# A change to a kernel

A Trainium2 kernel in raw Bass for eight cores. Each change is traced through the code before it is run; then its result is given, and at the end why.

## The inputs

From the reference program:

~~~python
kernel_name = 'mk_flamingo_gated_d1_seqx_r8_4e82dc'
~~~

The reference program's inputs, by name, type and shape, before any split over the cores:

~~~text
x: float32 [128, 64, 128]
ctx_1024: float32 [128, 64, 128]
mask_BxS2_bf1: bool [128, 64]
g_xattn: float32 [1]
g_ffn: float32 [1]
L0_xattn_gm: float32 [128]
L0_xattn_bm: float32 [128]
L0_xattn_gl: float32 [128]
L0_xattn_bl: float32 [128]
L0_xattn_Wq: float32 [128, 1024]
L0_xattn_Wk: float32 [128, 1024]
L0_xattn_Wv: float32 [128, 1024]
L0_xattn_Wo: float32 [1024, 128]
L0_ffn_U1: float32 [128, 32]
L0_ffn_V1: float32 [32, 512]
L0_ffn_b1: float32 [512]
L0_ffn_U2: float32 [512, 32]
L0_ffn_V2: float32 [32, 128]
L0_ffn_b2: float32 [128]
~~~

## The kernel

This version passes the check below. Parts that the changes do not touch are left out, as marked.

~~~python
from contextlib import ExitStack
import numpy as np
import concourse.bass as bass
from concourse import mybir
F32 = mybir.dt.float32
F32R = mybir.dt.float32r
BF16 = mybir.dt.bfloat16
U8 = mybir.dt.uint8
ALU = mybir.AluOpType
ACT = mybir.ActivationFunctionType
AX_X = mybir.AxisListType.X
NCORES = 8
# ... lines 13 to 20 stand in the diff
GAMMA, BETA, B2 = 0, 1, 2
def flamingo_gated_block(
    nc: bass.Bass,
    kv_in: bass.AP,
# ... lines 25 to 37 left out
):
    NG, _, GB, D = kv_in.shape
    NB = NG * GB
    F = mask.shape[1] // NB
    Q = P - F
    KV = F + Q
    NC = 2 * wqT.shape[2]
# ... lines 45 to 53 left out
    N_COLS, N_ROWS = cols.shape[1], rows.shape[1]
# ... lines 55 to 59 left out
    with ExitStack() as stack:
        def sb(name, shape, dt=F32):
            return stack.enter_context(nc.sbuf_tensor(name, shape, dt))
        def sem(name):
            return stack.enter_context(nc.semaphore(name))
        w_qk = sb("w_qk", [P, 2, NC, D])
        w_vo = sb("w_vo", [P, 2, NC, D])
        raw = sb("raw", [P, NB, D])
# ... lines 68 to 71 left out
        kvT = sb("kvT", [P, 2, GB, KV])
# ... lines 73 to 92 left out
        col = sb("col", [P, N_COLS])
        row = sb("row", [P, N_ROWS, D])
        b2_gated = sb("b2_gated", [P, D])
        mask_u8 = sb("mask_u8", [P, NB, F], U8)
# ... lines 97 to 123 left out
        b_sum = (raw[:, NB // 2:NB // 2 + 4, :], raw[:, NB // 2 + 4:NB // 2 + 8, :], kv[:, 1, :, :], kvT[:, 0, :, :])
        u_last = tT[:, 0, :, :, :].rearrange("p b h q -> p (b h q)").rearrange("p (h b q) -> p h b q", h=H, b=GB)
# ... lines 126 to 133 stand in the diff
        def in_pair(i):
            first = tiles_of(i)[0] % TG
            return min(i, NG - 1) % 2, slice(first, first + len(tiles_of(i)))
        def by_head(bank):
            return bank[:, :].rearrange("p (c d) -> p c d", d=D)
        bank = [stack.enter_context(nc.psum_tensor(f"bank{n}", [P, 512], F32)) for n in range(8)]
# ... lines 140 to 143 left out
        KVT_BANKS = [t_bank, tr_bank[0], y_bank, t_bank]
# ... lines 145 to 151 left out
        raw_in = [sem(f"raw_in{n}") for n in range(3)]
        wqk_in = [sem(f"wqk_in{n}") for n in range(2)]
        wvo_in = sem("wvo_in")
        cols_in = sem("cols_in")
        rows_in = sem("rows_in")
        mask_in = sem("mask_in")
# ... lines 158 to 170 left out
        z_done = sem("z_done")
        kv_scaled = sem("kv_scaled")
        kv_done = sem("kv_done")
        kv_hi_done = sem("kv_hi_done")
# ... lines 175 to 180 stand in the diff
        a_hi_done = sem("a_hi_done")
        a_lo_done = sem("a_lo_done")
# ... lines 183 to 231 left out
        block = stack.enter_context(nc.Block())
        @block.sync
# ... lines 234 to 246 stand in the diff
                         kv_in[2:NG].rearrange("g p b d -> p g b d")).then_inc(raw_in[2], 16)
            sp.wait_ge(fold_a, 4)
            for dst, src in ((u1_sb[:, :], u1), (v1_sb, v1), (u2_sb[:, :, :], u2), (v2_sb[:, :], v2)):
                sp.dma_start(dst, src).then_inc(ffn_w_in, 16)
            sp.wait_ge(u_done, 2 * FIRST)
            sp.dma_start(x1[:, :, :], x_in).then_inc(x_in_done, 16)
            for i in range(NG + 1):
                tiles = slice(tiles_of(i)[0], tiles_of(i)[-1] + 1)
                sp.wait_ge(fin_done, i + 1)
                sp.dma_start(out[:, tiles, :], fin[:, tiles, :]).then_inc(stored, 16)
            sp.wait_ge(stored, 16 * (NG + 1))
        @block.tensor
        def _(pe):
# ... lines 260 to 263 left out
            def fold(dst, n, j, left, right):
                c, rows_of = 4 * (n // 2) + j, slice(DH * (n % 2), DH * (n % 2 + 1))
# ... lines 266 to 274 stand in the diff
                    pe.wait_ge(b_lo_done, 4)
# ... lines 276 to 281 stand in the diff
                for n in range(2):
                    h = 2 * p + n
                    mm = split3(dst[:, n * GT:(n + 1) * GT], a_hi[:, h, :], a_lo[:, h, :],
                                latT_hi[:, g % 2, :, :].rearrange("p b q -> p (b q)"),
                                latT_lo[:, g % 2, :, :].rearrange("p b q -> p (b q)"))
                return mm
# ... lines 288 to 295 stand in the diff
                    pe.wait_ge(t0_out_act if p % 2 == 0 else t0_out_dve, (p - 4) // 2 + 1)
                t_pair(T0_BANKS[p % 4], 0, p).then_inc(t0_done, 1)
            def scores(s, h):
                g, k = s // GB, s % GB
                if g == 0:
                    if k == 0:
                        pe.wait_ge(t0_out_act, 2 if h == 0 else len(T0_ON_ACT))
                        pe.wait_ge(t0_out_dve, 2 if h == 0 else NC - len(T0_ON_ACT))
                elif k == 0 and h == 0:
                    pe.wait_ge(t_out, NC * g)
# ... lines 306 to 312 left out
            def t_beside(g, p):
                if p == 0:
# ... lines 315 to 317 left out
                    elif g == 2:
                        pe.wait_ge(t_out, NC)
                    else:
                        pe.wait_ge(kvT_out, 2 * g + 2)
                else:
                    pe.wait_ge(t_out, NC * (g - 1) + p)
# ... lines 324 to 326 left out
            def u_half(s, h):
# ... lines 328 to 342 left out
            def p_transposes(s, h):
# ... lines 344 to 350 left out
            def y_quarter(g, c):
# ... lines 352 to 364 left out
            def y_transposes(g):
# ... lines 366 to 384 left out
            def x_transposes(i):
# ... lines 386 to 396 left out
            def r_product(g):
# ... lines 398 to 403 left out
            def h_half(g, n):
# ... lines 405 to 438 left out
            def b_fold(m):
# ... lines 440 to 442 left out
                else:
                    pe.wait_ge(b_lo_done, 2)
                    pe.wait_ge(t0_out_dve, NC - len(T0_ON_ACT))
# ... lines 446 to 450 left out
            def a_fold(m):
                pe.wait_ge(wqk_in[m], 32)
                for j in range(4):
                    for n in (2 * m, 2 * m + 1):
                        mm = fold(FOLD_A[n], n, j, w_qk[:, 0, :, :], w_qk[:, 1, :, :])
                        if j == 3:
                            mm.then_inc(fold_a, 1)
            def keep_warm(n):
# ... lines 459 to 469 stand in the diff
            t_first(3)
            t_first(4)
            t_first(5)
            scores(0, 0)
# ... lines 474 to 626 stand in the diff
            x_transposes(3)
            s_product(0)
            h_half(1, 1)
            r_product(2)
            x_transposes(4)
# ... lines 632 to 645 left out
        def _(act):
            def kvT_rows(g):
                return KVT_BANKS[g][:, :].rearrange("p (b f) -> p b f", b=GB)
            def latents(g):
                e = g % 2
                wait(act, scores_done, 2 * GB * (g - 1))
                if g == 0:
                    act.wait_ge(cols_in, 16)
# ... lines 654 to 664 stand in the diff
            def t_to_sbuf(src, e, p):
                return act.activation(tT[:, e, :, 2 * p:2 * p + 2, :].rearrange("p b h q -> p h b q"),
                                      src[:, :].rearrange("p (h b q) -> p h b q", h=2, b=GB), ACT.Copy)
            def t_first(p):
                act.wait_ge(t0_done, p + 1)
                t_to_sbuf(T0_BANKS[p % 4], 0, p).then_inc(t0_out_act, 1)
            def t_beside(g, p):
                if p == 0:
                    wait(act, scores_done, 2 * GB * (g - 1))
                act.wait_ge(t_done, NC * (g - 1) + p + 1)
                t_to_sbuf(t_bank, g % 2, p).then_inc(t_out, 1)
            def exp_half(s, h):
# ... lines 677 to 679 left out
                for n in range(HB):
                    c = HB * h + n
                    mm = act.activation(probs[:, e, c, :], sc_bank[h][:, n * P:(n + 1) * P], ACT.Exp,
                                        bias=neg_max[:, e, c:c + 1], accum_out=sums[:, e, c:c + 1])
                mm.then_inc(exp_done, 1)
            def pt_hi_half(s, h):
                wait(act, u_done, 2 * (s - 1) + h + 1)
                act.wait_ge(pT_done, 2 * s + h + 1)
                act.activation(pt_hi[:, h * W2:(h + 1) * W2], tr_bank[h][:, :], ACT.Copy).then_inc(pT_hi_done, 1)
            def u_hi_half(s, h):
# ... lines 690 to 697 left out
            def y_to_sbuf(g):
                act.wait_ge(y_done, g + 1)
                wait(act, y_nat, g)
                act.activation(yT[:, :], y_bank[:, 0:GT], ACT.Copy).then_inc(yT_out, 1)
            def b_hi_part(n):
                act.wait_ge(fold_b, n + 1)
                act.activation(of_unit(b_hi, n), by_head(FOLD_B[n]), ACT.Copy).then_inc(b_hi_done, 1)
            def xT_hi_part(i):
                e, t = in_pair(i)
                cols_of = slice(t.start * P, t.stop * P)
                act.wait_ge(xT_done, i + 1)
                act.activation(xT_hi[:, e, cols_of], XT_BANKS[i][:, cols_of], ACT.Copy).then_inc(xT_hi_done, 1)
# ... lines 710 to 715 left out
            def gates():
                act.wait_ge(cols_in, 16)
                act.activation(tanh_g[:, :], col[:, G_XATTN:G_FFN + 1], ACT.Tanh).then_inc(gates_done, 1)
            def load_gelu_table():
                act.activation(gelu_table[:, :], tanh_g[:, 0:1], ACT.Gelu_apprx_tanh)
            def gelu_chunk(g, c):
# ... lines 722 to 724 left out
                    wait(act, s_done, g - 1)
# ... lines 726 to 743 stand in the diff
            t_first(5)
            t_first(6)
            exp_half(0, 0)
            b_hi_part(0)
            b_hi_part(1)
# ... lines 749 to 770 stand in the diff
            latents(2)
# ... lines 772 to 895 stand in the diff
            gelu_chunk(2, 1)
            gelu_chunk(2, 2)
            gelu_chunk(2, 3)
            gelu_chunk(3, 0)
            gelu_chunk(3, 1)
# ... lines 901 to 903 left out
        def _(dve):
            def statistics(g):
                dve.wait_ge(raw_in[RAW_OF[g]], 32 if g == 0 else 16)
                for b in range(GB):
                    mm = dve.bn_stats(kv_st[:, g % 2, b, :], raw[:, GB * g + b, :])
                mm.then_inc(ln_stats, 1)
            def mean_var(g):
                dve.wait_ge(ln_stats, g + 1)
                for b in range(GB):
                    mm = dve.bn_aggr(kv_mv[:, g % 2, b, :], kv_st[:, g % 2, b, :])
                mm.then_inc(ln_mean_var, 1)
            def variance(g):
                dve.wait_ge(ln_mean_var, g + 1)
                dve.tensor_scalar(kv_w[:, g % 2, :], kv_mv[:, g % 2, :, 1], var_mul[:, 0:1], var_add[:, 0:1],
                                  ALU.mult, ALU.add).then_inc(ln_var, 1)
            def standardise(g):
                e = g % 2
                dve.wait_ge(ln_rstd, g + 1)
# ... lines 922 to 930 stand in the diff
                dve.wait_ge(a_hi_done, n + 1)
                dve.scalar_tensor_tensor(of_unit(a_lo, n), by_head(FOLD_A[n]), SCALE, of_unit(a_hi, n).bitcast(F32),
                                         ALU.mult, ALU.subtract).then_inc(a_lo_done, 1)
            def b_lo_part(n):
                dve.wait_ge(b_hi_done, n + 1)
                dve.tensor_tensor(of_unit(b_lo, n), by_head(FOLD_B[n]), of_unit(b_hi, n).bitcast(F32),
                                  ALU.subtract).then_inc(b_lo_done, 1)
            def t_first(p):
# ... lines 939 to 942 left out
            def mask_half(s, h):
# ... lines 944 to 947 left out
                dve.tensor_tensor(v, v, mask_add[:, s, :].unsqueeze(1).to_broadcast([P, HB, F]),
                                  ALU.add).then_inc(masked, 1)
            def max_half(s, h):
# ... lines 951 to 954 left out
            def rsum_half(s, h):
                dve.wait_ge(exp_done, 2 * s + h + 1)
                half = slice(HB * h, HB * (h + 1))
                dve.reciprocal(rsum[:, s % 2, half], sums[:, s % 2, half]).then_inc(rsum_done, 1)
            def pt_half(s, h):
                wait(dve, u_done, 2 * (s - 1) + h + 1)
                dve.wait_ge(pT_done, 2 * s + h + 1)
                dve.tensor_copy(pt_first[:, h * W2:(h + 1) * W2], tr_bank[h][:, :]).then_inc(pT_lo_done, 1)
            def pt_lo_half(s, h):
# ... lines 964 to 967 left out
            def u_lo_half(s, h):
# ... lines 969 to 972 left out
            def add_attention(i):
# ... lines 974 to 990 left out
            def x1_mean(i):
# ... lines 992 to 996 left out
            def x1_variance(i):
                e, t = in_pair(i)
                dve.wait_ge(x1_mean_var, i + 1)
                dve.tensor_scalar(x1_w[:, e, t], x1_mv[:, e, t, 1], EPS, None, ALU.add).then_inc(x1_var, 1)
            def x1_normalised(i):
# ... lines 1002 to 1007 left out
            def xT_lo_part(i):
# ... lines 1009 to 1013 left out
            def ffn_lo():
# ... lines 1015 to 1019 left out
            def r_lo_part(g):
                dve.wait_ge(r_hi_done, g + 1)
                dve.tensor_tensor(r_stack[r_mid, g % 2, :], XT_BANKS[g][r_mid, GT:2 * GT],
                                  r_stack[r_mid, g % 2, :].bitcast(F32), ALU.subtract).then_inc(r_lo_done, 1)
# ... lines 1024 to 1029 left out
            def finish(i):
# ... lines 1031 to 1035 left out
                dve.scalar_tensor_tensor(fin[:, tiles, :], o.rearrange("p (t d) -> p t d", d=D), tanh_g[:, 1:2],
                                         x1_b2[:, tiles, :], ALU.mult, ALU.add).then_inc(fin_done, 1)
# ... lines 1038 to 1040 left out
            dve.memset(var_add[0:F, :], EPS)
            dve.memset(var_add[F:P, :], EPS * EPS).then_inc(var_consts, 1)
            dve.wait_ge(var_consts, 1)
            statistics(0)
# ... lines 1045 to 1052 stand in the diff
            t_first(1)
            t_first(3)
            statistics(1)
            mean_var(1)
# ... lines 1057 to 1242 stand in the diff
            x1_statistics(2)
# ... lines 1244 to 1252 stand in the diff
            x1_statistics(4)
            x1_mean(4)
            x1_variance(4)
            xT_lo_part(2)
# ... lines 1257 to 1272 left out
        def _(pool):
            def norm_half(s, h):
                pool.wait_ge(rsum_done, 2 * s + h + 1)
                v = probs[:, s % 2, HB * h:HB * (h + 1), :]
                pool.tensor_tensor(v, v, rsum[:, s % 2, HB * h:HB * (h + 1)].unsqueeze(2).to_broadcast([P, HB, KV]),
                                   ALU.mult).then_inc(probs_done, 1)
            def scale_rows(g):
                if g == 0:
                    pool.wait_ge(rows_in, 16)
                pool.wait_ge(z_done, g + 1)
# ... lines 1283 to 1286 left out
                pool.tensor_tensor(kv[:, g % 2, :, :], raw[:, GB * g:GB * (g + 1), :],
                                   row[:, GAMMA:GAMMA + 1, :].to_broadcast([P, GB, D]), ALU.mult).then_inc(kv_scaled, 1)
            def shift_rows(g):
                pool.wait_ge(kv_scaled, g + 1)
                pool.tensor_tensor(kv[:, g % 2, :, :], kv[:, g % 2, :, :],
                                   row[:, BETA:BETA + 1, :].to_broadcast([P, GB, D]), ALU.add).then_inc(kv_done, 1)
            def rows_hi(g):
                pool.wait_ge(kv_done, g + 1)
                wait(pool, u_done, 2 * GB * (g - 1))
                pool.tensor_copy(kv_hi[:, g % 2, :, :], kv[:, g % 2, :, :]).then_inc(kv_hi_done, 1)
            def rows_lo(g):
                pool.wait_ge(kv_hi_done, g + 1)
                pool.tensor_tensor(kv_lo[:, g % 2, :, :], kv[:, g % 2, :, :], kv_hi[:, g % 2, :, :].bitcast(F32),
                                   ALU.subtract).then_inc(kv_lo_done, 1)
            def x1_with_b2(g):
# ... lines 1302 to 1305 left out
                pool.tensor_tensor(x1_b2[:, tiles, :], x1[:, tiles, :],
                                   b2_gated[:, :].unsqueeze(1).to_broadcast([P, TG, D]), ALU.add).then_inc(x1_b2_done, 1)
            def rstd(g):
                if g == 0:
                    pool.wait_ge(half_done, 1)
                pool.wait_ge(ln_var, g + 1)
                pool.tensor_tensor(kv_r[:, g % 2, :], kv_w[:, g % 2, :], minus_half[:, :], ALU.pow).then_inc(ln_rstd, 1)
            def mask_rows():
                pool.wait_ge(mask_in, 16)
                pool.tensor_scalar(mask_add[:, :, :].rearrange("p b f -> p (b f)"),
                                   mask_u8[:, :, :].rearrange("p b f -> p (b f)"), -1.0, MASKED, ALU.add,
                                   ALU.mult).then_inc(mask_done, 1)
            def b2_gate():
                pool.wait_ge(gates_done, 1)
                pool.wait_ge(rows_in, 16)
                pool.tensor_scalar(b2_gated[:, :], row[:, B2, :], tanh_g[:, 1:2], None, ALU.mult).then_inc(b2_done, 1)
            def ffn_hi():
                pool.wait_ge(ffn_w_in, 64)
                pool.tensor_copy(u1_hi[:, :], u1_sb[:, :])
                pool.tensor_copy(v1_stack[:, :], v1_sb).then_inc(ffn_hi_done, 1)
            def x1_scale(i):
                e, t = in_pair(i)
                pool.wait_ge(x1_var, i + 1)
                pool.tensor_tensor(x1_r[:, e, t], x1_w[:, e, t], minus_half[:, t], ALU.pow).then_inc(x1_rstd, 1)
            def b_sum_part(n):
                heads = slice(4 * n, 4 * (n + 1))
                if n == 0:
                    pool.wait_ge(kvT_done, NG)
# ... lines 1334 to 1339 left out
                pool.tensor_tensor(b_sum[n], b_hi[:, heads, :].bitcast(F32), b_lo[:, heads, :].bitcast(F32),
                                   ALU.add).then_inc(b_sum_done, 1)
# ... lines 1342 to 1344 left out
            pool.affine_select(out=ident[:, :], in_=ident[:, :], compare_op=ALU.not_equal, fill=1.0, base=0,
# ... lines 1346 to 1415 stand in the diff
           L0_xattn_Wq, L0_xattn_Wk, L0_xattn_Wv, L0_xattn_Wo, L0_ffn_U1, L0_ffn_V1, L0_ffn_b1, L0_ffn_U2,
# ... lines 1417 to 1419 left out
    x, ctx, mask = np.asarray(x), np.asarray(ctx_1024), np.asarray(mask_BxS2_bf1)
    B, Q, D = x.shape
# ... lines 1422 to 1428 stand in the diff
        return np.broadcast_to(np.asarray(v).reshape(1, -1), (n, np.asarray(v).size))
    cols = np.concatenate([np.asarray(v).reshape(-1, P).T for v in (L0_xattn_gm, L0_xattn_bm, L0_xattn_gl, L0_xattn_bl)]
                          + [down(g_xattn), down(g_ffn), np.asarray(L0_ffn_b1).reshape(-1, P).T], axis=1)
    rows = np.stack([np.concatenate([down(L0_xattn_gm, F), down(L0_xattn_gl, Q)]),
                     np.concatenate([down(L0_xattn_bm, F), down(L0_xattn_bl, Q)]), down(L0_ffn_b2)], axis=1)
    u1, u2 = np.asarray(L0_ffn_U1), np.asarray(L0_ffn_U2)
    shared = {
# ... lines 1436 to 1438 left out
        "u1": np.tile(u1, (1, THIRDS)), "v1": np.tile(np.asarray(L0_ffn_V1), (THIRDS, 1)),
        "u2": np.ascontiguousarray(u2.reshape(-1, P, u2.shape[1]).transpose(1, 0, 2)),
        "v2": np.tile(np.asarray(L0_ffn_V2), (u2.shape[0] // P, 1)),
# ... lines 1442 to 1459 left out
~~~

## The check

Each version is built for the chip and then run in the instruction-level simulator with its race detector on. The run must end, and the outputs must be finite and agree with the reference within bounds. A version can fail by a data race, a semaphore race, a deadlock, NaN or inf, wrong values, a read of memory that it has not written, or a refusal by the build. The simulator fills memory that was never written with NaN and refuses most reads of bytes that still belong to an earlier tile.

## Change 1, to the kernel above

~~~diff
--- before.py
+++ after.py
@@ -13,8 +13,8 @@
 P = 128
 EPS = 1e-5
 MASKED = 3.0e38
-WARMING = 18
-KEPT_WARM = 3
+WARMING = 13
+KEPT_WARM = 2
 THIRDS = 3
 FIRST = 1
 GM, BM, GL, BL, G_XATTN, G_FFN, B1 = 0, 1, 2, 3, 4, 5, 6
@@ -126,8 +126,7 @@
         s_sb = kv[:, 0, :, :].rearrange("p (e t) d -> p e (t d)", e=2)
         r_mid, r_end = slice(RANK, 2 * RANK), slice(2 * RANK, R3)
         def of_unit(tile, n):
-            m = n // 2
-            return tile[:, :, :].rearrange("p (c e) d -> p e c d", e=2)[:, n % 2, 4 * m:4 * m + 4, :]
+            return tile[:, 4 * n:4 * (n + 1), :]
         def tiles_of(i):
             first = TG * i if i < NG - 1 else TG * (NG - 1) + i - (NG - 1)
             return range(first, first + (TG if i < NG - 1 else 1))
@@ -175,6 +174,8 @@
         kv_lo_done = sem("kv_lo_done")
         kvT_done = sem("kvT_done")
         kvT_out = sem("kvT_out")
+        kvT_first = sem("kvT_first")
+        z_first = sem("z_first")
         latT_hi_done = sem("latT_hi_done")
         latT_lo_done = sem("latT_lo_done")
         fold_a = sem("fold_a")
@@ -234,13 +235,11 @@
         def _(sp):
             sp.dma_start(raw[0:DH, 0:GB, :], kv_in[0, 0:DH, :, :]).then_inc(raw_in[0], 16)
             for n in range(2):
-                pairs = slice(NC // 2 * n, NC // 2 * (n + 1))
-                sp.dma_start(w_qk[:, 1, pairs, :], wkT[n]).then_inc(wqk_in[n], 16)
+                sp.dma_start(w_qk[:, 1, NC // 2 * n:NC // 2 * (n + 1), :], wkT[n]).then_inc(wqk_in[n], 16)
             sp.wait_ge(wqk_in[0], 32)
-            sp.dma_start(mask_u8[:, :, :].rearrange("p b f -> p (b f)"),
-                         mask).then_inc(mask_in, 16)
+            sp.dma_start(raw[:, GB:2 * GB, :], kv_in[1]).then_inc(raw_in[1], 16)
+            sp.dma_start(mask_u8[:, :, :].rearrange("p b f -> p (b f)"), mask).then_inc(mask_in, 16)
             sp.dma_start(row[:, :, :], rows).then_inc(rows_in, 16)
-            sp.dma_start(raw[:, GB:2 * GB, :], kv_in[1]).then_inc(raw_in[1], 16)
             for i, w in enumerate((wvT, wo)):
                 sp.dma_start(w_vo[:, i, :, :], w).then_inc(wvo_in, 16)
             sp.dma_start(raw[:, 2 * GB:NB, :].rearrange("p (g b) d -> p g b d", b=GB),
@@ -266,9 +265,10 @@
                 return pe.matmul(dst[:, j * P:(j + 1) * P], left[rows_of, c, :], right[rows_of, c, :],
                                  start=True, stop=True)
             def kv_transposes(g):
-                pe.wait_ge(z_done, g + 1)
                 if g == 0:
                     pe.wait_ge(ident_done, 1)
+                else:
+                    pe.wait_ge(z_done, g + 1)
                 if g == 1:
                     pe.wait_ge(a_lo_done, 3)
                 elif g == 2:
@@ -276,6 +276,10 @@
                 elif g == 3:
                     pe.wait_ge(t_out, NC * (g - 1))
                 for b in range(GB):
+                    if g == 0 and b < GB - 1:
+                        pe.wait_ge(z_first, b + 1)
+                    elif g == 0:
+                        pe.wait_ge(z_done, 1)
                     mm = pe.transpose(KVT_BANKS[g][:, b * P:(b + 1) * P], raw[:, GB * g + b, :], ident[:, :])
                 mm.then_inc(kvT_done, 1)
             def t_pair(dst, g, p):
@@ -288,8 +292,8 @@
             def t_first(p):
                 if p == 0:
                     pe.wait_ge(latT_lo_done, 1)
-                if p % 4 == 0:
-                    pe.wait_ge(a_lo_done, p // 2 + 2)
+                if p % 2 == 0:
+                    pe.wait_ge(a_lo_done, p // 2 + 1)
                 if p == 2:
                     pe.wait_ge(kvT_out, 2)
                 elif p >= 4:
@@ -459,11 +463,11 @@
                 for _ in range(n):
                     pe.matmul(y_bank[:, :], ones[:, 0:P], ones[:, :], start=True, stop=True)
             pe.wait_ge(ones_done, 1)
-            keep_warm(18)
+            keep_warm(WARMING)
+            a_fold(0)
             kv_transposes(0)
-            a_fold(0)
+            keep_warm(2)
             a_fold(1)
-            keep_warm(3)
             t_first(0)
             t_first(1)
             t_first(2)
@@ -474,153 +478,153 @@
             t_first(6)
             t_first(7)
             b_fold(0)
+            scores(0, 1)
             kv_transposes(1)
-            scores(0, 1)
             scores(1, 0)
             b_fold(1)
+            p_transposes(0, 0)
             t_beside(1, 0)
-            p_transposes(0, 0)
             scores(1, 1)
             t_beside(1, 1)
-            p_transposes(0, 1)
+            u_half(0, 0)
             scores(2, 0)
             t_beside(1, 2)
-            u_half(0, 0)
+            p_transposes(0, 1)
             scores(2, 1)
             t_beside(1, 3)
-            u_half(0, 1)
+            p_transposes(1, 0)
             scores(3, 0)
             t_beside(1, 4)
-            p_transposes(1, 0)
+            u_half(0, 1)
+            t_beside(1, 5)
             p_transposes(1, 1)
-            t_beside(1, 5)
+            kv_transposes(2)
             scores(3, 1)
+            t_beside(1, 6)
             u_half(1, 0)
-            t_beside(1, 6)
-            kv_transposes(2)
+            u_half(1, 1)
+            t_beside(1, 7)
             p_transposes(2, 0)
-            t_beside(1, 7)
             p_transposes(2, 1)
-            u_half(1, 1)
+            scores(4, 0)
             t_beside(2, 0)
-            scores(4, 0)
             u_half(2, 0)
+            scores(4, 1)
+            t_beside(2, 1)
             p_transposes(3, 0)
-            t_beside(2, 1)
-            scores(4, 1)
+            p_transposes(3, 1)
+            scores(5, 0)
             t_beside(2, 2)
             u_half(2, 1)
-            scores(5, 0)
-            p_transposes(3, 1)
-            u_half(3, 0)
             scores(5, 1)
             t_beside(2, 3)
             p_transposes(4, 0)
-            p_transposes(4, 1)
+            u_half(3, 0)
             scores(6, 0)
             t_beside(2, 4)
+            p_transposes(4, 1)
             u_half(3, 1)
+            y_quarter(0, 0)
+            t_beside(2, 5)
+            u_half(4, 0)
             scores(6, 1)
-            t_beside(2, 5)
-            y_quarter(0, 0)
+            u_half(4, 1)
             t_beside(2, 6)
             p_transposes(5, 0)
-            u_half(4, 0)
+            p_transposes(5, 1)
             scores(7, 0)
+            scores(7, 1)
             t_beside(2, 7)
-            p_transposes(5, 1)
-            u_half(4, 1)
-            scores(7, 1)
+            y_quarter(0, 1)
+            p_transposes(6, 0)
             kv_transposes(3)
-            y_quarter(0, 1)
+            u_half(5, 0)
             scores(8, 0)
-            p_transposes(6, 0)
+            scores(8, 1)
+            u_half(5, 1)
+            p_transposes(6, 1)
+            y_quarter(0, 2)
             t_beside(3, 0)
-            u_half(5, 0)
-            scores(8, 1)
-            t_beside(3, 1)
-            p_transposes(6, 1)
-            u_half(5, 1)
-            t_beside(3, 2)
-            p_transposes(7, 0)
             u_half(6, 0)
             scores(9, 0)
-            y_quarter(0, 2)
+            t_beside(3, 1)
+            p_transposes(7, 0)
+            p_transposes(7, 1)
             u_half(6, 1)
+            t_beside(3, 2)
+            scores(9, 1)
             t_beside(3, 3)
-            scores(9, 1)
-            p_transposes(7, 1)
+            scores(10, 0)
+            t_beside(3, 4)
+            y_quarter(0, 3)
             p_transposes(8, 0)
+            t_beside(3, 5)
             u_half(7, 0)
-            t_beside(3, 4)
-            scores(10, 0)
+            scores(10, 1)
+            p_transposes(8, 1)
+            scores(11, 0)
+            p_transposes(9, 0)
+            y_transposes(0)
             u_half(7, 1)
-            y_quarter(0, 3)
-            t_beside(3, 5)
-            p_transposes(8, 1)
-            p_transposes(9, 0)
-            scores(10, 1)
             u_half(8, 0)
-            scores(11, 0)
-            y_transposes(0)
-            y_quarter(1, 0)
             t_beside(3, 6)
             scores(11, 1)
+            y_quarter(1, 0)
+            p_transposes(9, 1)
+            p_transposes(10, 0)
             t_beside(3, 7)
             u_half(8, 1)
-            p_transposes(9, 1)
-            p_transposes(10, 0)
+            u_half(9, 0)
             scores(12, 0)
             y_quarter(1, 1)
-            u_half(9, 0)
+            u_half(9, 1)
+            p_transposes(10, 1)
+            u_half(10, 0)
             scores(12, 1)
-            p_transposes(10, 1)
+            y_quarter(1, 2)
+            scores(13, 0)
+            p_transposes(11, 0)
+            u_half(10, 1)
+            p_transposes(11, 1)
             x_transposes(0)
-            scores(13, 0)
-            u_half(9, 1)
-            y_quarter(1, 2)
-            p_transposes(11, 0)
-            p_transposes(11, 1)
-            u_half(10, 0)
             scores(13, 1)
-            u_half(10, 1)
             y_quarter(1, 3)
+            u_half(11, 0)
+            y_transposes(1)
             scores(14, 0)
             p_transposes(12, 0)
-            u_half(11, 0)
             p_transposes(12, 1)
+            u_half(11, 1)
             scores(14, 1)
-            y_transposes(1)
-            u_half(11, 1)
             y_quarter(2, 0)
+            u_half(12, 0)
             scores(15, 0)
+            p_transposes(13, 0)
             y_quarter(2, 1)
             r_product(0)
-            u_half(12, 0)
-            u_half(12, 1)
-            p_transposes(13, 0)
             p_transposes(13, 1)
             scores(15, 1)
+            u_half(12, 1)
+            u_half(13, 0)
+            p_transposes(14, 0)
             y_quarter(2, 2)
             y_quarter(2, 3)
-            u_half(13, 0)
             u_half(13, 1)
-            p_transposes(14, 0)
+            u_half(14, 0)
+            x_transposes(1)
             p_transposes(14, 1)
             y_last(0, 0)
-            u_half(14, 0)
-            x_transposes(1)
-            u_half(14, 1)
             p_transposes(15, 0)
             p_transposes(15, 1)
+            u_half(14, 1)
             y_last(0, 1)
-            r_product(1)
             y_transposes(2)
+            h_half(0, 0)
             u_half(15, 0)
             u_half(15, 1)
-            h_half(0, 0)
+            r_product(1)
+            h_half(0, 1)
             y_last(1, 0)
-            h_half(0, 1)
             y_last(1, 1)
             h_half(1, 0)
             x_transposes(2)
@@ -654,11 +658,12 @@
                 act.wait_ge(kvT_done, g + 1)
                 act.activation(latT_hi[:, e, :, :], kvT_rows(g)[:, :, F:KV], ACT.Identity, scale=col[:, GL:GL + 1],
                                bias=col[:, BL:BL + 1]).then_inc(latT_hi_done, 1)
-                act.activation(kvT[:, e, :, F:KV], kvT_rows(g)[:, :, F:KV], ACT.Identity, scale=col[:, GL:GL + 1],
-                               bias=col[:, BL:BL + 1]).then_inc(kvT_out, 1)
+                if g > 0:
+                    act.activation(kvT[:, e, :, F:KV], kvT_rows(g)[:, :, F:KV], ACT.Identity, scale=col[:, GL:GL + 1],
+                                   bias=col[:, BL:BL + 1]).then_inc(kvT_out, 1)
             def context(g):
                 act.activation(kvT[:, g % 2, :, 0:F], kvT_rows(g)[:, :, 0:F], ACT.Identity, scale=col[:, GM:GM + 1],
-                               bias=col[:, BM:BM + 1]).then_inc(kvT_out, 1)
+                               bias=col[:, BM:BM + 1]).then_inc(kvT_out, 2 if g == 0 else 1)
             def a_hi_part(n):
                 act.wait_ge(fold_a, n + 1)
                 act.activation(of_unit(a_hi, n), by_head(FOLD_A[n]), ACT.Copy, scale=SCALE).then_inc(a_hi_done, 1)
@@ -726,18 +731,16 @@
                 act.activation(gelu[:, g % 2, c, :], H_BANKS[g][c // 2][:, (c % 2) * GT:(c % 2 + 1) * GT],
                                ACT.Gelu_apprx_tanh, bias=col[:, B1 + c:B1 + c + 1]).then_inc(gelu_done, 1)
             act.dma_start(raw[DH:P, 0:GB, :], kv_in[0, DH:P, :, :]).then_inc(raw_in[0], 16)
+            act.dma_start(w_qk[:, 0, 0:NC // 2, :], wqT[0]).then_inc(wqk_in[0], 16)
             act.dma_start(col[:, :], cols).then_inc(cols_in, 16)
-            for n in range(2):
-                pairs = slice(NC // 2 * n, NC // 2 * (n + 1))
-                act.dma_start(w_qk[:, 0, pairs, :], wqT[n]).then_inc(wqk_in[n], 16)
+            act.dma_start(w_qk[:, 0, NC // 2:NC, :], wqT[1]).then_inc(wqk_in[1], 16)
             load_exp_table()
+            a_hi_part(0)
             latents(0)
-            a_hi_part(0)
+            context(0)
             a_hi_part(1)
             a_hi_part(2)
-            gates()
             a_hi_part(3)
-            context(0)
             t_first(0)
             t_first(2)
             t_first(4)
@@ -749,22 +752,22 @@
             latents(1)
             context(1)
             exp_half(0, 1)
+            b_hi_part(2)
             t_beside(1, 0)
             exp_half(1, 0)
-            b_hi_part(2)
             t_beside(1, 1)
             exp_half(1, 1)
+            b_hi_part(3)
             t_beside(1, 2)
-            b_hi_part(3)
             exp_half(2, 0)
-            u_hi_half(0, 0)
             t_beside(1, 3)
             exp_half(2, 1)
             t_beside(1, 4)
+            u_hi_half(0, 0)
+            u_hi_half(0, 1)
             pt_hi_half(1, 0)
+            t_beside(1, 5)
             pt_hi_half(1, 1)
-            u_hi_half(0, 1)
-            t_beside(1, 5)
             exp_half(3, 0)
             t_beside(1, 6)
             u_hi_half(1, 0)
@@ -772,124 +775,125 @@
             t_beside(1, 7)
             pt_hi_half(2, 0)
             pt_hi_half(2, 1)
+            exp_half(3, 1)
+            t_beside(2, 0)
+            exp_half(4, 0)
             u_hi_half(1, 1)
-            t_beside(2, 0)
-            exp_half(3, 1)
             u_hi_half(2, 0)
             t_beside(2, 1)
-            exp_half(4, 0)
+            exp_half(4, 1)
             pt_hi_half(3, 0)
-            exp_half(4, 1)
             t_beside(2, 2)
+            exp_half(5, 0)
             pt_hi_half(3, 1)
-            exp_half(5, 0)
+            t_beside(2, 3)
             u_hi_half(2, 1)
-            t_beside(2, 3)
-            exp_half(5, 1)
             u_hi_half(3, 0)
+            context(2)
             t_beside(2, 4)
-            context(2)
             pt_hi_half(4, 0)
             u_hi_half(3, 1)
+            pt_hi_half(4, 1)
+            exp_half(5, 1)
             t_beside(2, 5)
-            pt_hi_half(4, 1)
+            u_hi_half(4, 0)
             exp_half(6, 0)
+            exp_half(6, 1)
+            pt_hi_half(5, 0)
             t_beside(2, 6)
-            u_hi_half(4, 0)
-            exp_half(6, 1)
+            gates()
+            pt_hi_half(5, 1)
+            u_hi_half(4, 1)
             t_beside(2, 7)
-            pt_hi_half(5, 0)
-            pt_hi_half(5, 1)
             exp_half(7, 0)
+            exp_half(7, 1)
+            pt_hi_half(6, 0)
             latents(3)
             context(3)
-            exp_half(7, 1)
+            u_hi_half(5, 0)
+            u_hi_half(5, 1)
+            exp_half(8, 0)
             t_beside(3, 0)
-            u_hi_half(4, 1)
-            pt_hi_half(6, 0)
-            u_hi_half(5, 0)
+            pt_hi_half(6, 1)
+            exp_half(8, 1)
             t_beside(3, 1)
-            exp_half(8, 0)
-            u_hi_half(5, 1)
-            pt_hi_half(6, 1)
+            exp_half(9, 0)
+            t_beside(3, 2)
             pt_hi_half(7, 0)
-            exp_half(8, 1)
-            t_beside(3, 2)
+            pt_hi_half(7, 1)
+            t_beside(3, 3)
+            exp_half(9, 1)
+            t_beside(3, 4)
             u_hi_half(6, 0)
             u_hi_half(6, 1)
-            exp_half(9, 0)
-            t_beside(3, 3)
-            pt_hi_half(7, 1)
-            u_hi_half(7, 0)
-            t_beside(3, 4)
-            exp_half(9, 1)
+            exp_half(10, 0)
             pt_hi_half(8, 0)
-            u_hi_half(7, 1)
-            exp_half(10, 0)
             t_beside(3, 5)
             y_to_sbuf(0)
+            u_hi_half(7, 0)
+            exp_half(10, 1)
             pt_hi_half(8, 1)
-            exp_half(10, 1)
             pt_hi_half(9, 0)
+            u_hi_half(7, 1)
+            t_beside(3, 6)
             u_hi_half(8, 0)
-            t_beside(3, 6)
             exp_half(11, 0)
             t_beside(3, 7)
+            u_hi_half(8, 1)
+            u_hi_half(9, 0)
             pt_hi_half(9, 1)
-            u_hi_half(8, 1)
+            pt_hi_half(10, 0)
             exp_half(11, 1)
+            pt_hi_half(10, 1)
+            u_hi_half(9, 1)
             exp_half(12, 0)
-            pt_hi_half(10, 0)
-            u_hi_half(9, 0)
-            xT_hi_part(0)
-            pt_hi_half(10, 1)
+            u_hi_half(10, 0)
             exp_half(12, 1)
-            u_hi_half(9, 1)
-            u_hi_half(10, 0)
-            exp_half(13, 0)
             pt_hi_half(11, 0)
             pt_hi_half(11, 1)
-            exp_half(13, 1)
+            xT_hi_part(0)
+            exp_half(13, 0)
             y_to_sbuf(1)
             u_hi_half(10, 1)
             u_hi_half(11, 0)
-            exp_half(14, 0)
+            exp_half(13, 1)
             pt_hi_half(12, 0)
             pt_hi_half(12, 1)
             u_hi_half(11, 1)
+            exp_half(14, 0)
             exp_half(14, 1)
+            u_hi_half(12, 0)
             pt_hi_half(13, 0)
             pt_hi_half(13, 1)
+            pt_hi_half(14, 0)
+            u_hi_half(12, 1)
+            u_hi_half(13, 0)
+            exp_half(15, 0)
             r_hi_part(0)
-            u_hi_half(12, 0)
-            u_hi_half(12, 1)
-            exp_half(15, 0)
             exp_half(15, 1)
-            y_to_sbuf(2)
-            u_hi_half(13, 0)
-            pt_hi_half(14, 0)
             pt_hi_half(14, 1)
             u_hi_half(13, 1)
             xT_hi_part(1)
             pt_hi_half(15, 0)
+            u_hi_half(14, 0)
+            y_to_sbuf(2)
+            u_hi_half(14, 1)
             pt_hi_half(15, 1)
-            u_hi_half(14, 0)
-            u_hi_half(14, 1)
             u_hi_half(15, 0)
+            u_hi_half(15, 1)
             r_hi_part(1)
-            u_hi_half(15, 1)
             load_gelu_table()
             gelu_chunk(0, 0)
             gelu_chunk(0, 1)
             gelu_chunk(0, 2)
             gelu_chunk(0, 3)
-            gelu_chunk(1, 0)
             xT_hi_part(2)
             xT_hi_part(3)
+            gelu_chunk(1, 0)
             gelu_chunk(1, 1)
-            gelu_chunk(1, 2)
             r_hi_part(2)
             xT_hi_part(4)
+            gelu_chunk(1, 2)
             gelu_chunk(1, 3)
             r_hi_part(3)
             gelu_chunk(2, 0)
@@ -922,9 +926,20 @@
                 for b in range(GB):
                     mm = dve.tensor_scalar(raw[:, GB * g + b, :], raw[:, GB * g + b, :], kv_mv[:, e, b, 0:1],
                                            kv_r[:, e, b:b + 1], ALU.subtract, ALU.mult)
+                    if g == 0 and b < GB - 1:
+                        mm.then_inc(z_first, 1)
                 mm.then_inc(z_done, 1)
+            def latents_first():
+                dve.wait_ge(cols_in, 16)
+                dve.wait_ge(kvT_done, 1)
+                dve.tensor_scalar(kvT[:, 0, :, F:KV], KVT_BANKS[0][:, :].rearrange("p (b f) -> p b f", b=GB)[:, :, F:KV],
+                                  col[:, GL:GL + 1], col[:, BL:BL + 1], ALU.mult, ALU.add).then_inc(kvT_first, 1)
             def lat_lo(g):
-                dve.wait_ge(kvT_out, 2 * g + 1)
+                if g == 0:
+                    dve.wait_ge(kvT_first, 1)
+                    dve.wait_ge(latT_hi_done, 1)
+                else:
+                    dve.wait_ge(kvT_out, 2 * g + 1)
                 dve.tensor_tensor(latT_lo[:, g % 2, :, :], kvT[:, g % 2, :, F:KV], latT_hi[:, g % 2, :, :].bitcast(F32),
                                   ALU.subtract).then_inc(latT_lo_done, 1)
             def a_lo_part(n):
@@ -1045,8 +1060,9 @@
             mean_var(0)
             variance(0)
             standardise(0)
+            a_lo_part(0)
+            latents_first()
             lat_lo(0)
-            a_lo_part(0)
             a_lo_part(1)
             a_lo_part(2)
             a_lo_part(3)
@@ -1057,186 +1073,186 @@
             variance(1)
             mask_half(0, 0)
             max_half(0, 0)
+            t_first(7)
             standardise(1)
-            t_first(7)
             rsum_half(0, 0)
             b_lo_part(0)
             b_lo_part(1)
             mask_half(0, 1)
             max_half(0, 1)
+            mask_half(1, 0)
             lat_lo(1)
-            mask_half(1, 0)
             max_half(1, 0)
+            statistics(2)
+            pt_half(0, 0)
+            mask_half(1, 1)
             rsum_half(0, 1)
-            statistics(2)
+            max_half(1, 1)
+            b_lo_part(2)
             mean_var(2)
-            mask_half(1, 1)
-            max_half(1, 1)
-            pt_half(0, 0)
-            pt_half(0, 1)
+            variance(2)
             mask_half(2, 0)
             rsum_half(1, 0)
             max_half(2, 0)
-            b_lo_part(2)
             b_lo_part(3)
+            rsum_half(1, 1)
             mask_half(2, 1)
-            rsum_half(1, 1)
             max_half(2, 1)
-            variance(2)
-            u_lo_half(0, 0)
+            pt_half(0, 1)
+            standardise(2)
+            rsum_half(2, 0)
+            rsum_half(2, 1)
             mask_half(3, 0)
             max_half(3, 0)
-            standardise(2)
+            u_lo_half(0, 0)
+            u_lo_half(0, 1)
             pt_lo_half(1, 0)
-            rsum_half(2, 0)
-            rsum_half(2, 1)
             pt_lo_half(1, 1)
             mask_half(3, 1)
+            max_half(3, 1)
+            u_lo_half(1, 0)
             statistics(3)
             rsum_half(3, 0)
-            u_lo_half(0, 1)
-            u_lo_half(1, 0)
             lat_lo(2)
-            max_half(3, 1)
             pt_lo_half(2, 0)
-            pt_lo_half(2, 1)
             mask_half(4, 0)
             max_half(4, 0)
+            rsum_half(3, 1)
+            mean_var(3)
+            pt_lo_half(2, 1)
+            mask_half(4, 1)
+            max_half(4, 1)
             u_lo_half(1, 1)
-            mean_var(3)
             u_lo_half(2, 0)
-            mask_half(4, 1)
+            mask_half(5, 0)
+            max_half(5, 0)
+            rsum_half(4, 0)
             variance(3)
-            rsum_half(3, 1)
-            max_half(4, 1)
             pt_lo_half(3, 0)
-            rsum_half(4, 0)
-            mask_half(5, 0)
+            mask_half(5, 1)
             rsum_half(4, 1)
-            max_half(5, 0)
+            rsum_half(5, 0)
             pt_lo_half(3, 1)
-            mask_half(5, 1)
+            u_lo_half(2, 1)
+            u_lo_half(3, 0)
+            mask_half(6, 0)
             max_half(5, 1)
-            rsum_half(5, 0)
-            u_lo_half(2, 1)
-            mask_half(6, 0)
-            u_lo_half(3, 0)
-            mask_half(6, 1)
-            rsum_half(5, 1)
             max_half(6, 0)
             pt_lo_half(4, 0)
             u_lo_half(3, 1)
             pt_lo_half(4, 1)
+            rsum_half(5, 1)
+            mask_half(6, 1)
             max_half(6, 1)
             standardise(3)
+            u_lo_half(4, 0)
             rsum_half(6, 0)
-            u_lo_half(4, 0)
             mask_half(7, 0)
+            mask_half(7, 1)
             max_half(7, 0)
+            pt_lo_half(5, 0)
             rsum_half(6, 1)
-            mask_half(7, 1)
             max_half(7, 1)
-            pt_lo_half(5, 0)
+            u_lo_half(4, 1)
             pt_lo_half(5, 1)
+            pt_lo_half(6, 0)
+            mask_half(8, 0)
             lat_lo(3)
             rsum_half(7, 0)
             rsum_half(7, 1)
-            mask_half(8, 0)
             max_half(8, 0)
-            u_lo_half(4, 1)
-            pt_lo_half(6, 0)
             u_lo_half(5, 0)
+            u_lo_half(5, 1)
             mask_half(8, 1)
             max_half(8, 1)
-            u_lo_half(5, 1)
+            pt_lo_half(6, 1)
             rsum_half(8, 0)
-            pt_lo_half(6, 1)
             mask_half(9, 0)
             max_half(9, 0)
+            mask_half(9, 1)
+            max_half(9, 1)
+            mask_half(10, 0)
+            max_half(10, 0)
             pt_lo_half(7, 0)
-            u_lo_half(6, 0)
-            u_lo_half(6, 1)
-            ffn_lo()
-            mask_half(9, 1)
             rsum_half(8, 1)
             rsum_half(9, 0)
-            max_half(9, 1)
+            u_lo_half(6, 0)
             pt_lo_half(7, 1)
-            mask_half(10, 0)
-            max_half(10, 0)
+            u_lo_half(6, 1)
             pt_lo_half(8, 0)
-            rsum_half(9, 1)
-            u_lo_half(7, 0)
-            u_lo_half(7, 1)
             mask_half(10, 1)
             max_half(10, 1)
+            u_lo_half(7, 0)
+            rsum_half(9, 1)
             rsum_half(10, 0)
+            add_attention(0)
             mask_half(11, 0)
-            add_attention(0)
             x1_statistics(0)
-            max_half(11, 0)
             pt_lo_half(8, 1)
             pt_lo_half(9, 0)
+            max_half(11, 0)
+            rsum_half(10, 1)
+            u_lo_half(7, 1)
+            u_lo_half(8, 0)
+            x1_mean(0)
             mask_half(11, 1)
-            u_lo_half(8, 0)
+            x1_variance(0)
             max_half(11, 1)
-            x1_mean(0)
-            rsum_half(10, 1)
-            x1_variance(0)
+            u_lo_half(8, 1)
+            u_lo_half(9, 0)
+            pt_lo_half(9, 1)
+            pt_lo_half(10, 0)
+            x1_normalised(0)
             mask_half(12, 0)
             rsum_half(11, 0)
+            rsum_half(11, 1)
             max_half(12, 0)
-            pt_lo_half(9, 1)
-            x1_normalised(0)
+            u_lo_half(9, 1)
             mask_half(12, 1)
-            u_lo_half(8, 1)
-            u_lo_half(9, 0)
-            rsum_half(11, 1)
+            pt_lo_half(10, 1)
             max_half(12, 1)
-            pt_lo_half(10, 0)
-            pt_lo_half(10, 1)
+            ffn_lo()
+            u_lo_half(10, 0)
+            rsum_half(12, 0)
             mask_half(13, 0)
             max_half(13, 0)
-            rsum_half(12, 0)
-            rsum_half(12, 1)
-            u_lo_half(9, 1)
+            pt_lo_half(11, 0)
+            xT_lo_part(0)
             mask_half(13, 1)
             max_half(13, 1)
-            u_lo_half(10, 0)
-            pt_lo_half(11, 0)
+            rsum_half(12, 1)
             pt_lo_half(11, 1)
-            rsum_half(13, 0)
-            mask_half(14, 0)
-            max_half(14, 0)
-            xT_lo_part(0)
-            rsum_half(13, 1)
             u_lo_half(10, 1)
             u_lo_half(11, 0)
+            mask_half(14, 0)
+            add_attention(1)
+            rsum_half(13, 0)
+            rsum_half(13, 1)
+            max_half(14, 0)
             pt_lo_half(12, 0)
+            pt_lo_half(12, 1)
+            u_lo_half(11, 1)
             mask_half(14, 1)
-            add_attention(1)
+            max_half(14, 1)
+            mask_half(15, 0)
+            rsum_half(14, 0)
+            pt_lo_half(13, 0)
+            max_half(15, 0)
             x1_statistics(1)
-            max_half(14, 1)
-            u_lo_half(11, 1)
-            pt_lo_half(12, 1)
+            rsum_half(14, 1)
             x1_mean(1)
-            mask_half(15, 0)
             x1_variance(1)
-            max_half(15, 0)
+            pt_lo_half(13, 1)
+            pt_lo_half(14, 0)
             mask_half(15, 1)
-            rsum_half(14, 0)
-            rsum_half(14, 1)
             max_half(15, 1)
-            pt_lo_half(13, 0)
-            pt_lo_half(13, 1)
+            x1_normalised(1)
             r_lo_part(0)
             rsum_half(15, 0)
-            x1_normalised(1)
             rsum_half(15, 1)
-            pt_lo_half(14, 0)
             pt_lo_half(14, 1)
+            pt_lo_half(15, 0)
             xT_lo_part(1)
-            pt_lo_half(15, 0)
             pt_lo_half(15, 1)
             add_attention(2)
             add_attention(3)
@@ -1244,9 +1260,9 @@
             x1_statistics(3)
             x1_mean(2)
             x1_mean(3)
-            r_lo_part(1)
             x1_variance(2)
             x1_variance(3)
+            r_lo_part(1)
             x1_normalised(2)
             x1_normalised(3)
             add_attention(4)
@@ -1346,70 +1362,70 @@
                                pattern=[[-1, P]], channel_multiplier=1).then_inc(ident_done, 1)
             rstd(0)
             mask_rows()
-            b2_gate()
             rstd(1)
+            scale_rows(0)
             norm_half(0, 0)
-            scale_rows(0)
+            shift_rows(0)
             norm_half(0, 1)
-            shift_rows(0)
-            scale_rows(1)
+            rstd(2)
+            norm_half(1, 0)
+            norm_half(1, 1)
+            norm_half(2, 0)
             rows_hi(0)
             rows_lo(0)
-            norm_half(1, 0)
-            norm_half(1, 1)
-            rstd(2)
-            scale_rows(2)
-            norm_half(2, 0)
+            scale_rows(1)
             norm_half(2, 1)
             norm_half(3, 0)
             norm_half(3, 1)
             norm_half(4, 0)
+            shift_rows(1)
             norm_half(4, 1)
-            ffn_hi()
-            shift_rows(1)
-            shift_rows(2)
+            norm_half(5, 0)
             rows_hi(1)
             rows_lo(1)
-            norm_half(5, 0)
+            scale_rows(2)
+            shift_rows(2)
             norm_half(5, 1)
             rstd(3)
-            scale_rows(3)
-            rows_hi(2)
             norm_half(6, 0)
             norm_half(6, 1)
+            rows_hi(2)
             norm_half(7, 0)
+            scale_rows(3)
+            norm_half(7, 1)
             b_sum_part(0)
-            shift_rows(3)
-            norm_half(7, 1)
+            b_sum_part(1)
+            ffn_hi()
             norm_half(8, 0)
             norm_half(8, 1)
-            b_sum_part(1)
-            rows_hi(3)
             norm_half(9, 0)
             rows_lo(2)
-            rows_lo(3)
             norm_half(9, 1)
+            b2_gate()
             norm_half(10, 0)
-            b_sum_part(2)
-            b_sum_part(3)
+            shift_rows(3)
+            rows_hi(3)
+            x1_scale(0)
             norm_half(10, 1)
-            x1_scale(0)
             norm_half(11, 0)
             norm_half(11, 1)
             norm_half(12, 0)
+            norm_half(12, 1)
             x1_with_b2(0)
-            norm_half(12, 1)
+            rows_lo(3)
             norm_half(13, 0)
             norm_half(13, 1)
             x1_with_b2(1)
-            x1_scale(1)
+            b_sum_part(2)
+            b_sum_part(3)
             norm_half(14, 0)
             norm_half(14, 1)
+            x1_scale(1)
             norm_half(15, 0)
             norm_half(15, 1)
-            x1_with_b2(2)
             x1_scale(2)
             x1_scale(3)
+            x1_with_b2(2)
             x1_with_b2(3)
             x1_scale(4)
 def kernel(x, ctx_1024, mask_BxS2_bf1, g_xattn, g_ffn, L0_xattn_gm, L0_xattn_bm, L0_xattn_gl, L0_xattn_bl,
@@ -1422,7 +1438,7 @@
     F = ctx.shape[1]
     NB = B // NCORES
     def by_pair_of_heads(w):
-        return np.ascontiguousarray(np.asarray(w).reshape(-1, P, D).transpose(1, 0, 2))
+        return np.ascontiguousarray(np.asarray(w).reshape(-1, 2, 4, P // 2, D).transpose(1, 3, 0, 2, 4).reshape(P, -1, D))
     def in_halves(w):
         return np.ascontiguousarray(by_pair_of_heads(w).reshape(P, 2, -1, D).transpose(1, 0, 2, 3))
     def down(v, n=P):
~~~

### Trace

1. Hunks in order.
- WARMING and KEPT_WARM become 13 and 2.
- `of_unit` takes `4 * n:4 * (n + 1)`.
- Semaphores `kvT_first` and `z_first` are new.
- SP loads `raw` group 1 before the mask and rows.
- `kv_transposes(0)` waits per tile on `z_first`, then on `z_done`.
- PE `t_first` waits on `a_lo_done` at even p.
- PE runs `a_fold(0)` before `kv_transposes(0)` and `keep_warm(2)` before `a_fold(1)`; its schedule is reordered.
- ACT `latents(0)` no longer writes `kvT`, and `context(0)` adds 2 to `kvT_out`.
- ACT issues `a_hi_part(0)` first and `context(0)` directly after `latents(0)`; `gates()` moves later.
- DVE gains `latents_first`, reading `KVT_BANKS[0]` and writing `kvT[:, 0, :, F:KV]`.
- `lat_lo(0)` waits on `kvT_first` and `latT_hi_done`.
- The DVE and Pool schedules are reordered.
- `by_pair_of_heads` lays out weights differently.

2. Is the head layout consistent? The new reshape is (m, e, j, d) with head = 8m+4e+j. The transpose puts (e, d) on partitions and (m, j) in the c index. `fold` uses `c = 4 * (n // 2) + j` and row half `n % 2`, so unit n holds heads 8(n//2)+4(n%2)+j = 4n+j. Unit 0 holds heads 0-3, unit 1 holds 4-7 and unit 3 holds 12-15. `of_unit` writes exactly those heads. The host layout and `of_unit` agree.

3. Does `t_first(p)` read ready heads? Pair p needs heads 2p and 2p+1, in unit p//2. The waits are 1 at p=0, 2 at p=2, 3 at p=4 and 4 at p=6. Odd p shares its unit with the preceding even p. Data is covered. Whether T0_BANKS[0] or [1] is FOLD_A[1] stands in left-out lines. `scores(0, 0)` waits for `t0_out_dve` 2, and DVE runs `a_lo_part(3)` before `t_first(1)` and `t_first(3)`, so a weaker PE wait does not let scores overtake the last fold reader.

4. `z_first`: `standardise(0)` increments it for b = 0, 1, 2 and puts `z_done` on b = 3. PE waits 1, 2, 3 and then `z_done` 1. Each transpose has its raw tile, and there is one incrementing engine. `z_done` still reaches g+1, as Pool's `scale_rows` expects.

5. Start-up cycle? PE `a_fold(0)` needs only `wqk_in[0]` at 32, one load from SP and one from ACT. ACT `a_hi_part(0)` waits for `fold_a` 1, then DVE `a_lo_part(0)` for `a_hi_done` 1. `kv_transposes(0)` follows on PE without waiting for either. Both `latents(0)` and `latents_first` wait for `kvT_done` 1. DVE finished `standardise(0)` before `a_lo_part(0)`. No engine waits on a later item here.

6. `kvT_out`: the old code reached 2 through latents then context. Now one instruction adds 2, so a waiter at 2 still means context is done. `lat_lo(1)` waits 3, the first increment of group 1. The overview lists compute increments of 1; whether 2 on a compute instruction is refused is not settled by a printed line. The latent half of `kvT` is now guarded by `kvT_first`: `lat_lo(0)` waits for it, PE waits for `latT_lo_done` 1 before `t_first(0)`, and scores come later on PE. That new write reaches its readers.

7. Who reads PSUM bank `t_bank` after `kv_transposes(0)`? On ACT: `act.wait_ge(kvT_done, g + 1)` and an activation from `kvT_rows(0)[:, :, F:KV]`, then `context(0)` reads columns 0:F of the same bank. On DVE: `dve.wait_ge(kvT_done, 1)` and a `tensor_scalar` from `KVT_BANKS[0]`. Both become ready on the same increment.

8. Does another wait order those two engines? ACT passed `a_hi_part(0)` before `latents(0)`; DVE passed `a_lo_part(0)` before `latents_first`. `a_lo_part(0)` needs `a_hi_done` 1, which fires before `latents(0)` and orders nothing after it. The `latT_hi_done` wait is in `lat_lo(0)`, issued after `latents_first`. ACT waits on nothing raised by `latents_first`. `cols_in` 16 is awaited by both and separates nothing. The accesses cover all 128 partitions of one 2 KiB bank and may coincide. The Trainium skill's PSUM page states that ScalarE and VectorE reading one bank × quadrant together raises PSUM_COLLISION and returns wrong data, even with no write involved. This suspicion stays open as an unordered bank access.

9. Does the old code show such a pair? `a_lo_part` waits on `a_hi_done`, `b_lo_part` on `b_hi_done`, and `r_lo_part` on `r_hi_done`. Those pairs are ordered, and the old latent activations both ran on ACT. The new pair lacks such a wait.

10. Is bank reuse after these reads safe? `t_first(2)` waits for `kvT_out` 2, the end of `context(0)`. The DVE read ended before `latT_lo_done` 1, awaited at `t_first(0)`. The later PE write is ordered against both readers.

11. Pool aliases: `b_sum[0]` and `b_sum[1]` overwrite raw tiles 8-11 and 12-15. `scale_rows(2)` and `scale_rows(3)` come earlier on Pool. `b_sum[2]` is `kv[:, 1]`, and `rows_lo(3)` precedes `b_sum_part(2)`. `rows_hi(3)` waits for `u_done` 16, which needs `norm_half(7, 1)`, issued earlier. `b2_gate` waits for `gates_done`, whose instruction sits on ACT before work that needs `norm_half(10, 0)`. No cycle is seen.

12. PE `p_transposes(0, 0)` now precedes `t_beside(1, 0)` and writes a tr bank where group 1's kv transposes may be unread by `context(1)`. Its waits are in left-out lines, so no finding rests on it.

13. Weighing: layout, thresholds, start-up order and aliases hold. The remaining fault is the unordered ACT and DVE access to `KVT_BANKS[0]`, met at the first group. It is a conflict between reads only, so a check that looks solely for conflicts involving a write could let it through. The forecast is a PSUM bank conflict there, with considerable doubt.

Verdict before the run: it fails with a data race (chance of passing: 47 in 100).

### Result

The version failed with a data race.

~~~text
PsumBankConflict: PSUM bank conflict (core 0): DVE READ(bank6) and the earlier Activation READ(bank6) both use PSUM bank 6, partitions 0-31, and nothing orders them: the earlier instruction is Activation instruction #8 and engine DVE is only synchronized with Activation instructions through #6.
Prior Instruction I-1238 : ACT Activation out=[dt.float32@kvT_set:[[1024, 128], [128, 4], [1, 64]]] in=[dt.float32@bank6_set:[[512, 128], [128, 4], [1, 64]], dt.float32@col_set+1:[[10, 128], [1, 1]], dt.float32@col_set:[[10, 128], [1, 1]], 0] func=ActivationFunctionType.Identity  update:S[kvT_out]+=2
Current Instruction I-1755 : DVE TensorScalarPtr wait:S[kvT_done]>=1 out=[dt.float32@kvT_set+64:[[1024, 128], [128, 4], [1, 64]]] in=[dt.float32@bank6_set+64:[[512, 128], [128, 4], [1, 64]], dt.float32@col_set+2:[[10, 128], [1, 1]], dt.float32@col_set+3:[[10, 128], [1, 1]]] op0=AluOpType.mult reverse0=False op1=AluOpType.add reverse1=False apply_transpose=False is_tensor_scalar_addr=False is_scalar_tensor_tensor=False is_tensor_tensor_scan=False negate_second_output=False  update:S[kvT_first]++1
~~~

## Why change 1 failed

Another version passed the same check. Against the failing version:

~~~diff
--- before.py
+++ after.py
@@ -174,7 +174,6 @@
         kv_lo_done = sem("kv_lo_done")
         kvT_done = sem("kvT_done")
         kvT_out = sem("kvT_out")
-        kvT_first = sem("kvT_first")
         z_first = sem("z_first")
         latT_hi_done = sem("latT_hi_done")
         latT_lo_done = sem("latT_lo_done")
@@ -658,12 +657,11 @@
                 act.wait_ge(kvT_done, g + 1)
                 act.activation(latT_hi[:, e, :, :], kvT_rows(g)[:, :, F:KV], ACT.Identity, scale=col[:, GL:GL + 1],
                                bias=col[:, BL:BL + 1]).then_inc(latT_hi_done, 1)
-                if g > 0:
-                    act.activation(kvT[:, e, :, F:KV], kvT_rows(g)[:, :, F:KV], ACT.Identity, scale=col[:, GL:GL + 1],
-                                   bias=col[:, BL:BL + 1]).then_inc(kvT_out, 1)
+                act.activation(kvT[:, e, :, F:KV], kvT_rows(g)[:, :, F:KV], ACT.Identity, scale=col[:, GL:GL + 1],
+                               bias=col[:, BL:BL + 1]).then_inc(kvT_out, 1)
             def context(g):
                 act.activation(kvT[:, g % 2, :, 0:F], kvT_rows(g)[:, :, 0:F], ACT.Identity, scale=col[:, GM:GM + 1],
-                               bias=col[:, BM:BM + 1]).then_inc(kvT_out, 2 if g == 0 else 1)
+                               bias=col[:, BM:BM + 1]).then_inc(kvT_out, 1)
             def a_hi_part(n):
                 act.wait_ge(fold_a, n + 1)
                 act.activation(of_unit(a_hi, n), by_head(FOLD_A[n]), ACT.Copy, scale=SCALE).then_inc(a_hi_done, 1)
@@ -929,17 +927,8 @@
                     if g == 0 and b < GB - 1:
                         mm.then_inc(z_first, 1)
                 mm.then_inc(z_done, 1)
-            def latents_first():
-                dve.wait_ge(cols_in, 16)
-                dve.wait_ge(kvT_done, 1)
-                dve.tensor_scalar(kvT[:, 0, :, F:KV], KVT_BANKS[0][:, :].rearrange("p (b f) -> p b f", b=GB)[:, :, F:KV],
-                                  col[:, GL:GL + 1], col[:, BL:BL + 1], ALU.mult, ALU.add).then_inc(kvT_first, 1)
             def lat_lo(g):
-                if g == 0:
-                    dve.wait_ge(kvT_first, 1)
-                    dve.wait_ge(latT_hi_done, 1)
-                else:
-                    dve.wait_ge(kvT_out, 2 * g + 1)
+                dve.wait_ge(kvT_out, 2 * g + 1)
                 dve.tensor_tensor(latT_lo[:, g % 2, :, :], kvT[:, g % 2, :, F:KV], latT_hi[:, g % 2, :, :].bitcast(F32),
                                   ALU.subtract).then_inc(latT_lo_done, 1)
             def a_lo_part(n):
@@ -1061,7 +1050,6 @@
             variance(0)
             standardise(0)
             a_lo_part(0)
-            latents_first()
             lat_lo(0)
             a_lo_part(1)
             a_lo_part(2)
~~~

The message pairs `context(0)` on ACT with `latents_first` on DVE. Its ACT instruction I-1238 writes `kvT` columns from 0 and does `kvT_out` += 2. Its DVE instruction I-1755 increments `kvT_first`. Both read bank 6, which is `KVT_BANKS[0]`.

DVE waits only for `cols_in` and `kvT_done` 1. ACT's `latents(0)` waits for the same two, and `context(0)` follows it directly. DVE's last link to ACT is `a_hi_done` 1, awaited in `a_lo_part(0)`. That fits "synchronized with Activation instructions through #6", with `latents(0)` likely #7 and `context(0)` #8. The wait for `latT_hi_done` stands in `lat_lo(0)`, after the DVE read. The read in `latents(0)` is likewise unordered with it.

The deciding rule is on the Trainium skill's PSUM page: two engines on one bank × quadrant collide, reads against reads included. The message applies it.

The repair deletes `latents_first` and its call and gives the `kvT` latent write back to ACT. The three reads of the bank, two in `latents(0)` and one in `context(0)`, then all sit on ACT's queue, and `lat_lo` reads only SBUF after `kvT_out` 1. That is a cure. A chip would be harmed when the accesses overlap: by the same page, `PSUM_COLLISION`, status 1004 and mostly wrong read data. Such a chip run was not run.

The trace in hindsight. Steps 7 and 8 decided it: one `kvT_done` increment releases both engines, and the only earlier link is `a_hi_done` 1, raised before `latents(0)`. Recounted: head 4n+j in step 2, `z_first` 1, 2, 3 in step 4, and `u_done` 16 in step 11 all hold.

The result settles step 13's doubt: the checker does report a conflict between two reads. It also settles step 6's: the build accepted an increment of 2, since the message shows `kvT_out` += 2. Step 3's possible overlap of `T0_BANKS` with `FOLD_A` and step 12's transpose waits rested on left-out lines; the passing version keeps both orders and passes in the simulator.

To carry over. When a change moves one of several PSUM reads from one engine to another, check for a wait that orders it against every remaining reader of that bank × quadrant. A shared wait on the producer does not order the readers, and the absence of a write does not excuse them.
